# A change to a kernel

A Trainium2 kernel in raw Bass. Each change is traced through the code before it is run; then its result is given, and at the end why.

## The inputs

From the reference program:

~~~python
kernel_name = 'mk_early_fusion_d1_tok_img512_r4_4524a9'
~~~

The reference program's inputs, by name, type and shape:

~~~text
x: float32 [64, 3, 96, 96]
txt: float32 [64, 128, 128]
L0_tok_W_main: float32 [64, 768]
L0_tok_b_main: float32 [64]
L0_tok_W_sx: float32 [16, 768]
L0_tok_b_sx: float32 [16]
L0_tok_W_sy: float32 [16, 768]
L0_tok_b_sy: float32 [16]
L0_tok_ln_g: float32 [128]
L0_tok_ln_b: float32 [128]
L0_attn_Wqkv: float32 [384, 128]
L0_attn_bqkv: float32 [384]
L0_attn_Wproj: float32 [128, 128]
L0_attn_bproj: float32 [128]
L0_ffn_ln1_g: float32 [128]
L0_ffn_ln1_b: float32 [128]
L0_ffn_wq: float32 [128, 128]
L0_ffn_wk: float32 [128, 128]
L0_ffn_wv: float32 [128, 128]
L0_ffn_wo: float32 [128, 128]
L0_ffn_ln2_g: float32 [128]
L0_ffn_ln2_b: float32 [128]
L0_ffn_wr: float32 [128, 64]
L0_ffn_w1: float32 [64, 128, 512]
L0_ffn_b1: float32 [64, 512]
L0_ffn_w2: float32 [64, 512, 128]
L0_ffn_b2: float32 [64, 128]
~~~

## The kernel

This version passes the check below. Parts that the changes do not touch are left out, as marked.

~~~python
from contextlib import ExitStack
import concourse.bass as bass
from concourse import mybir
F32 = mybir.dt.float32
U32 = mybir.dt.uint32
BF16 = mybir.dt.bfloat16
ALU = mybir.AluOpType
ACT = mybir.ActivationFunctionType
AX = mybir.AxisListType
B = 64
NP = 6
IMG = 36
TXT = 128
N = IMG + TXT
H = 128
HALF = N // 2
NH = 8
HD = H // NH
E = 64
F = 512
FC = F // 128
CAP = 2 * (B * N * 2 // E)
SLOTS = E * CAP
ROW = H + 1
CHOICES = B * N * 2
SCALE = HD ** -0.5
EPS = 1e-5
# ... lines 28 to 35 stand in the diff
PARTS = ((0, SPLIT), (SPLIT, HALF))
def program(nc, x, txt, w_tok, b_tok, ln_g, ln_b, moves, ident_d, tri, rope, w_qk0, b_qk0, w_v0, b_v0,
            w_o0, w_qk1, one_row, w_v1, w_o1, g1, be1, g2, be2, w_r, w1, b1, w2, b2, out):
    with ExitStack() as ctx:
        def sb(name, shape, dt=F32):
            return ctx.enter_context(nc.sbuf_tensor(name, shape, dt))
# ... lines 42 to 48 stand in the diff
        ident = sb("ident", [128, 128])
        trif = sb("trif", [HALF, HALF])
        trib = sb("trib", [HALF, HALF], BF16)
        allb = sb("allb", [HALF, HALF], BF16)
        movem = sb("movem", [128, 4, 128])
        wtok = sb("wtok", [128, 6, 128])
        btok = sb("btok", [128, 1])
# ... lines 56 to 73 left out
        iota = sb("iota", [HALF, E])
        zeros = sb("zeros", [128, 2 * ROW])
        mhalf = sb("mhalf", [128, 8])
        b1c = sb("b1c", [128, E, FC])
        def two(name, shape, dt=F32):
            return [sb(f"{name}{p}", shape, dt) for p in range(2)]
# ... lines 80 to 85 left out
        x2 = two("x2", [HALF, 2, 2, ROW])
        ln = range(3)
# ... lines 88 to 93 left out
        rt = two("rt", [128, 8, N])
        qk = two("qk", [128, 4, N])
        qkb = two("qkb", [128, 4, N], BF16)
        keys = two("keys", [128, 4, 2, N])
        qm = two("qm", [128, 2, N])
        mx = two("mx", [HALF, 2, NH * 32])
# ... lines 100 to 106 stand in the diff
        oT = two("oT", [128, 2, N])
        lg = two("lg", [HALF, 2, E])
        v8 = two("v8", [HALF, 2, 8])
        i8 = two("i8", [HALF, 2, 8], U32)
        dif = two("dif", [HALF, 2])
        e2 = two("e2", [HALF, 2])
        ix = two("ix", [HALF, 2, 2])
        oh = two("oh", [HALF, 2, 2, E], BF16)
        ohs = two("ohs", [HALF, 2, E], BF16)
        before = two("before", [HALF, 2, E])
        taken = two("taken", [HALF, E])
# ... lines 118 to 120 left out
        mnp = two("mnp", [HALF, 2, 2])
        slf = two("slf", [HALF, 2, 2])
        scu = two("scu", [HALF, 2, 2], U32)
# ... lines 124 to 128 left out
        with ExitStack() as early:
# ... lines 130 to 135 left out
            gpad = sa("gpad", [128, GRP, 8, 8])
            tok = sa("tok", [2 * IMG, 8, H])
            tok2 = sa("tok2", [2 * IMG, 8, H])
            tstat = sa("tstat", [2 * IMG, 8, 6])
            tmv = sa("tmv", [2 * IMG, 8, 2])
# ... lines 141 to 157 stand in the diff
        tmpd = [f[:, 12 * H:16 * H].rearrange("p (t c) -> p t c", t=4) for f in flat]
        patch_consts_in = sem("patch_consts_in")
        consts_in = sem("consts_in")
        xs_in = [sem(f"xs_in{i}") for i in range(2)]
        memset_done = sem("memset_done")
        iota_done = sem("iota_done")
        tables_step = sem("tables_step")
        slots_zeroed = sem("slots_zeroed")
        choices_zeroed = sem("choices_zeroed")
        patch_rows = sem("patch_rows")
        patch_ps = sem("patch_ps")
        patch_sb = sem("patch_sb")
        emb_ps = sem("emb_ps")
        emb_sb = sem("emb_sb")
        tokT_ps = sem("tokT_ps")
        tokT_sb = sem("tokT_sb")
        tok_ps = sem("tok_ps")
# ... lines 175 to 189 stand in the diff
        xin_ready = sems("xin_ready")
        xh2_step = sems("xh2_step")
# ... lines 192 to 211 left out
        h_ready = sems("h_ready")
# ... lines 213 to 223 left out
        taken_ready = sem("taken_ready")
        cnt_read = sems("cnt_read")
        slot_step = sems("slot_step")
# ... lines 227 to 243 stand in the diff
        fin_out = [sem(f"fin_out{p}") for p in range(BUFS)]
        patch_consts = [
            (ident[:, :], ident_d), (movem[:, :, :], moves.rearrange("s p n -> p s n")),
            (wtok[:, :, :], w_tok.rearrange("(k p) n -> p k n", p=128)), (btok[:, :], b_tok),
            (lng[:, :], ln_g.broadcast_to([2 * IMG, H])), (lnb[:, :], ln_b.broadcast_to([2 * IMG, H])),
# ... lines 249 to 256 left out
        def c1(n):
            return n + 1
        def c2(n, a):
            return n * 2 + (a + 1)
# ... lines 261 to 264 left out
        def n2(it, p):
            return it * 2 + (p + 1)
        def settled(eng):
            eng.sem_inc(waits_passed, 1)
        R = [ps[:, 4 * p:4 * p + 4, :] for p in range(2)]
        def bank(p, b, rows, c0, c1):
            return ps[0:rows, 4 * p + b, c0:c1]
        def schedule(eng, half, tail):
            last = B // 2 - 1
# ... lines 274 to 284 left out
        def patch_order(eng, patches, tokens_of):
            last = B // GRP // 2 - 1
            patches(0, 0)
            with eng.Fori(0, last) as m:
                patches(m, 1)
                tokens_of(m, 0)
                patches(m + 1, 0)
                tokens_of(m, 1)
# ... lines 293 to 313 stand in the diff
        @block.sync
        def _(sp):
            for s in fin_out:
                sp.sem_inc(s, 32)
            for dst, src in patch_consts:
                sp.dma_start(dst, src).then_inc(patch_consts_in, 16)
# ... lines 320 to 326 left out
            for dst, src in consts:
                sp.dma_start(dst, src).then_inc(consts_in, 16)
            with sp.Fori(0, B // GRP // 2 - 1) as m:
                for i in range(2):
                    sp.wait_ge(patch_rows, n2(m, i) + 1)
                    load_patches(m + 1, i)
            def load_image(p, image):
                sp.dma_start(hin[p][0:IMG, 0, :], tokens[image, :, :].rearrange("o n c -> (o n) c")).then_inc(hin_in[p], 16)
# ... lines 335 to 338 left out
            sp.wait_ge(tok_out, 16 + 16)
            for p in range(2):
                load_image(p, bass.ds(p, 1))
            sp.wait_ge(tok_out, 16 * 4 + 16)
            with sp.Fori(0, B // 2 - 1) as n:
                for p in range(2):
# ... lines 345 to 384 stand in the diff
                    o = out.rearrange("b (t q) c -> q (b t) c", t=2)
                    for q0, q1 in PARTS:
                        sp.dma_start(o[q0:q1, bass.ds(it * 16 + 4 * p, 4), :], fin[p][q0:q1, :, :]).then_inc(fin_out[p], 16)
            for p in range(BUFS):
# ... lines 389 to 395 stand in the diff
                def turn_chunk(k):
                    if not (first(m) and i == 0):
                        pe.wait_ge(patch_sb, m * 12 + (6 * i + k))
                        pe.wait_ge(tok_sb, m * 2 + i)
                    elif k > 1:
                        pe.wait_ge(patch_sb, k)
# ... lines 402 to 404 left out
                    ins.then_inc(patch_ps, 1)
                pe.wait_ge(patch_rows, n2(m, i) + 1)
                turn_chunk(0)
                for k in range(6):
                    if k < 5:
                        turn_chunk(k + 1)
                    pe.wait_ge(patch_sb, m * 12 + (6 * i + k + 1) + 1)
# ... lines 412 to 526 left out
            def half(light, heavy, more=True):
                lp, la, lnum = light
                if heavy:
                    hp, ha, hn = heavy
# ... lines 531 to 585 left out
            def tail(n):
# ... lines 587 to 590 left out
                    logits(p, n)
                for p in range(2):
# ... lines 593 to 626 stand in the diff
                act.sem_inc(s, 1)
            act.wait_ge(memset_done, 1)
            act.wait_ge(patch_consts_in, 16 * len(patch_consts))
            with act.Fori(0, 2) as it:
                for i in range(2):
                    act.wait_ge(emb_ps, it * 2 + (i + 1) + 1)
                    act.wait_ge(tokT_ps, it * 2 + i + 1)
                    for j in range(NP):
                        ins = act.activation(gpad[:, :, 1:7, 1 + j],
                                             ps[:, 2 + j // 3, (j % 3) * ROWS:(j % 3 + 1) * ROWS].rearrange("p (b i) -> p b i", i=NP),
# ... lines 637 to 648 stand in the diff
                act.activation(pT[p][:, s, 4 * half:4 * half + 4, :].rearrange("p (b g) n -> p b (g n)", b=2),
                               R[p][0:HALF, 2 * half:2 * half + 2, 0:2 * N], ACT.Exp, scale=SCALE).then_inc(exp_done[p], 1)
            def copy_turned(p, a, n):
                act.wait_ge(xT_ps[p], c2(n, a))
# ... lines 653 to 657 left out
            def copy_rows(p, n):
                act.wait_ge(x2T_ps[p], c1(n))
                act.activation(x2T[p][:, :], bank(p, 1, 128, 0, N), ACT.Identity).then_inc(x2T_ready[p], 1)
            def copy_logits(p, n):
                act.wait_ge(lg_ps[p], c1(n))
# ... lines 663 to 668 left out
            def half(light, heavy, more=True):
                lp, la, lnum = light
                if heavy:
                    hp, ha, hn = heavy
# ... lines 673 to 703 left out
                elif more:
                    act.wait_ge(qk_roped[lp], c1(lnum))
# ... lines 706 to 708 left out
                if heavy and ha == 0 and not first(hn):
                    copy_logits(hp, hn - 1)
                    act.wait_ge(idx_ready[hp], c1(hn - 1))
                    act.activation(e2[hp][:, :], dif[hp][:, :], ACT.Exp).then_inc(e2_ready[hp], 1)
            def tail(n):
# ... lines 714 to 716 left out
                    copy_logits(p, n)
                for p in range(2):
# ... lines 719 to 733 stand in the diff
                    act.wait_ge(fin_ready, it * BUFS + (p + 1))
                    for q0, q1 in PARTS:
                        act.dma_start(yl[p][q0:q1, :, :, :], y[q0:q1, bass.ds(it * 16 + 4 * p, 4)]).then_inc(yl_in[p], 16)
        @block.gpsimd
        def _(pool):
            pool.memset(mhalf[:, :], -0.5)
            pool.iota(iota[:, :], [[1, E]], base=0, channel_multiplier=0, allow_small_or_imprecise_dtypes=True
                      ).then_inc(iota_done, 1)
            pool.wait_ge(iota_done, 1)
            settled(pool)
            for n, s in enumerate([tok_out, *ey_out]):
                pool.dma_start(scratch[n:n + 1, :], iota[0:1, :]).then_inc(s, 16)
            with pool.Fori(0, 4) as it:
# ... lines 747 to 769 stand in the diff
                pool.wait_ge(ve_ready[l][p], count)
# ... lines 771 to 777 stand in the diff
                pool.wait_ge(ve_ready[1][p], n * 2 + 1)
                pool.tensor_tensor(rs[1][p][:, :, 1], ve[1][p][:, :, 1], mhalf[0:HALF, 0:2], ALU.pow
                                   ).then_inc(rs_ready[1][p], 1)
            def normalize(l, p, n, src, out, done):
                pool.wait_ge(rs_ready[l][p], n * 2 + 2 if l == 1 else c1(n))
                settled(pool)
# ... lines 784 to 786 left out
                ins.then_inc(done[p], 1)
            def expert_rows(p, n):
                pool.wait_ge(h_ready[p], c2(n, 1))
# ... lines 790 to 794 left out
                pool.tensor_tensor(xh2[p][:, :, :], xh2[p][:, :, :], g2r[:, None, :].broadcast_to([HALF, 2, H]),
                                   ALU.mult).then_inc(xh2_step[p], 1)
                if not first(n):
                    pool.wait_ge(scat_out[p], n * 64)
                    settled(pool)
                pool.tensor_scalar(x2[p][:, :, :, H], x2[p][:, :, :, H], float(4 * N), None, ALU.add)
                pool.wait_ge(xh2_step[p], n * 2 + 2)
                pool.tensor_tensor(x2[p][:, :, :, 0:H], xh2[p][:, :, None, :].broadcast_to([HALF, 2, 2, H]),
# ... lines 803 to 813 stand in the diff
                lp, la, lnum = light
                next_image = heavy and heavy[1] == 1 and not (isinstance(heavy[2], int) and heavy[2] == B // 2 - 1)
# ... lines 816 to 824 left out
                else:
                    if more:
                        pool.wait_ge(rope_step[lp], lnum * 3 + 3)
                        pool.tensor_tensor(qk[lp][:, :, :], rt[lp][:, 0:4, :], rt[lp][:, 4:8, :], ALU.add
                                           ).then_inc(qk_roped[lp], 1)
                    if not first(lnum):
# ... lines 831 to 840 stand in the diff
                deviations(0, p, 0)
# ... lines 842 to 860 stand in the diff
            dve.memset(allb[:, :], 1.0)
            dve.memset(taken[0][:, :], 0.0).then_inc(taken_ready, 1)
            for p in range(2):
                dve.memset(bank(p, 0, 128, 2 * N, 32 * BLOCKS), 1.0)
                dve.memset(keys[p][:, :, :, :], 0.0)
# ... lines 866 to 868 left out
            def gather_patches(m, i):
                dve.wait_ge(xs_in[i], m * (16 * GRP) + 16 * GRP)
                dve.wait_ge(patch_ps, m * 12 + 6 * i + 1)
# ... lines 872 to 874 left out
                ins.then_inc(patch_rows, 1)
            def patches(m, i):
                for k in range(6):
                    dve.wait_ge(patch_ps, m * 12 + (6 * i + k + 1) + 1)
                    if k < 2:
                        dve.wait_ge(emb_ps, m * 2 + i + 1)
                    b = 6 * (k % 2)
                    dve.tensor_copy(xT[k % 2][:, :, :], ps[:, b:b + 2, 0:288]).then_inc(patch_sb, 1)
            def tokens_of(m, i, more=True):
                dve.wait_ge(tok_ps, m * 2 + (i + 1) + 1)
                dve.wait_ge(tok_out, m * 32 + (16 * i + 16))
                dve.tensor_copy(tok[:, :, :].rearrange("p (g q) c -> p g (q c)", g=2), ps[0:2 * IMG, 6:8, :]
                                ).then_inc(tok_sb, 1)
                dve.wait_ge(tok_sb, m * 2 + (i + 1) + 1)
# ... lines 889 to 892 left out
                settled(dve)
                for q in range(8):
                    ins = dve.bn_aggr(tmv[:, q, :], tstat[:, q, :])
# ... lines 896 to 902 stand in the diff
                ins.then_inc(tok_norm, 1)
            gather_patches(0, 0)
            def first_patches(m, i):
                patches(m, i)
                if first(m) and i == 0:
# ... lines 908 to 910 left out
            dve.tensor_copy(trib[:, :], trif[:, :]).then_inc(tables_step, 1)
            for g in range(4):
                dve.tensor_scalar(ropeb[:, g, :], ropet[:, g, :], bqk0[:, g:g + 1], None, ALU.mult)
                dve.tensor_scalar(rt[0][:, g, :], ropet[:, 4 + g, :], bqk0[:, 4 + g:5 + g], onerow[:, 0:1] if g >= 2 else 0.0,
                                  ALU.mult, ALU.add).then_inc(tables_step, 1)
            dve.wait_ge(tables_step, 5)
            dve.tensor_tensor(ropeb[:, :, :], ropeb[:, :, :], rt[0][:, 0:4, :], ALU.add).then_inc(tables_step, 1)
            dve.wait_ge(iota_done, 1)
# ... lines 919 to 930 stand in the diff
                    ins = dve.tensor_scalar(out[p][:, t, :], src[p][:, t, :], mv[l][p][:, t, 0:1], rs[l][p][:, t, c:c + 1],
                                            ALU.subtract, ALU.mult)
                ins.then_inc(done[p], 1)
            def add_residual(p, a, n):
                dve.wait_ge(y_ps[p], c2(n, a))
                if a == 1:
                    dve.wait_ge(xin_ready[p], c1(n))
                    if not first(n):
                        dve.wait_ge(resid_ready[p], c1(n - 1))
                        dve.wait_ge(xh2_step[p], n * 2)
                dve.tensor_tensor((h1 if a == 0 else xm)[p][:, :, :],
                                  bank(p, 2, HALF, 0, 2 * H).rearrange("p (t c) -> p t c", t=2),
                                  (hin if a == 0 else xin)[p][:, :, :], ALU.add).then_inc(h_ready[p], 1)
                dve.wait_ge(h_ready[p], c2(n, a))
# ... lines 945 to 950 left out
            def top_two(p, n):
# ... lines 952 to 969 left out
                dve.tensor_tensor(ohs[p][:, :, :], oh[p][:, :, 0, :], oh[p][:, :, 1, :], ALU.add).then_inc(ohs_ready[p], 1)
            def read_counts(p, n):
                dve.wait_ge(cnt_ps[p], c1(n))
# ... lines 973 to 977 left out
                dve.wait_ge(cnt_read[p], c1(n))
                dve.sem_inc(taken_ready, 1)
            def find_slots(p, n):
                dve.tensor_tensor(sel[p][:, :, :, :], before[p][:, :, None, :].broadcast_to([HALF, 2, 2, E]),
                                  oh[p][:, :, :, :], ALU.mult).then_inc(slot_step[p], 1)
                dve.wait_ge(slot_step[p], n * 7 + 1)
                dve.tensor_reduce(pos[p][:, :, :], sel[p][:, :, :, :], AX.X, ALU.add).then_inc(slot_step[p], 1)
                dve.wait_ge(slot_step[p], n * 7 + 2)
                dve.tensor_scalar(keep[p][:, :, :], pos[p][:, :, :], float(CAP), None, ALU.is_lt)
                dve.tensor_scalar(mnp[p][:, :, :], pos[p][:, :, :], float(CAP - 1), None, ALU.min).then_inc(slot_step[p], 1)
                dve.wait_ge(slot_step[p], n * 7 + 3)
                dve.scalar_tensor_tensor(slf[p][:, :, :], ix[p][:, :, :], float(CAP), mnp[p][:, :, :], ALU.mult, ALU.add)
                dve.tensor_scalar(off[p][:, :, :], keep[p][:, :, :], -BIG, BIG, ALU.mult, ALU.add).then_inc(slot_step[p], 1)
                dve.wait_ge(slot_step[p], n * 7 + 4)
                if not first(n):
                    dve.wait_ge(scat_out[p], n * 64)
                dve.tensor_tensor(scu[p][:, :, :], slf[p][:, :, :], off[p][:, :, :], ALU.add).then_inc(scu_ready[p], 1)
                dve.wait_ge(e2_ready[p], c1(n))
                dve.tensor_scalar(gt[p][:, :, 1], e2[p][:, :], 1.0, None, ALU.add).then_inc(slot_step[p], 1)
# ... lines 997 to 999 left out
                dve.tensor_tensor(gt[p][:, :, 1], gt[p][:, :, 0], e2[p][:, :], ALU.mult).then_inc(slot_step[p], 1)
                dve.wait_ge(slot_step[p], n * 7 + 7)
                dve.tensor_tensor(gate[:, bass.ds(n * 8 + 4 * p, 4)], gt[p][:, :, :].rearrange("p t k -> p (t k)"),
                                  keep[p][:, :, :].rearrange("p t k -> p (t k)"), ALU.mult).then_inc(gate_done[p], 1)
            def denominators(p, a, n):
                dve.wait_ge(o_ps[p], c2(n, a))
# ... lines 1006 to 1088 left out
                dve.wait_ge(hin_in[p], 48)
                statistics(0, p, 0, hin)
# ... lines 1091 to 1123 stand in the diff
                for p in range(BUFS):
                    dve.wait_ge(yl_in[p], it * 32 + 32)
                    dve.wait_ge(fin_out[p], it * 32 + 32)
                    for t in range(4):
                        ins = dve.scalar_tensor_tensor(tmpd[p][:, t, :], yl[p][:, t, 0, :],
                                                       gate[:, bass.ds(it * 32 + (8 * p + 2 * t), 1)],
                                                       resid[:, bass.ds(it * 16 + (4 * p + t), 1), :].rearrange("p o c -> p (o c)"),
                                                       ALU.mult, ALU.add)
                    ins.then_inc(fin_step, 1)
                    dve.wait_ge(fin_step, it * BUFS + (p + 1))
# ... lines 1134 to 1160 left out
    before = np.triu(np.ones((HALF, HALF), np.float32), 1)
# ... lines 1162 to 1212 left out
~~~

## The check

Each version is built for the chip and then run in the instruction-level simulator with its race detector on. The run must end, and the outputs must be finite and agree with the reference within bounds. A version can fail by a data race, a semaphore race, a deadlock, NaN or inf, wrong values, a read of memory that it has not written, or a refusal by the build. The simulator fills memory that was never written with NaN and refuses most reads of bytes that still belong to an earlier tile.

## Change 1, to the kernel above

~~~diff
--- before.py
+++ after.py
@@ -28,8 +28,10 @@
 GRP = 16
 BLOCKS = -(-2 * N // 32)
 ROWS = GRP * NP
-MAIN = CAP // 128
-TAIL = CAP - MAIN * 128
+STEPS = -(-CAP // 128)
+LASTROW = CAP - 128
+BLOCKS_MAX = (E + (CHOICES - 1) // 128 + 3) // 4 * 4
+RING = 4
 BIG = 65536.0
 BUFS = 4
 SPLIT = HALF // 16 * 16
@@ -42,7 +44,7 @@
         def sem(name):
             return ctx.enter_context(nc.semaphore(name))
         tokens = nc.dram_tensor("tokens", [B, IMG, H], F32).ap()
-        slots_x = nc.dram_tensor("slots_x", [SLOTS, ROW], F32).ap()
+        slots_x = nc.dram_tensor("slots_x", [SLOTS + 128, ROW], F32).ap()
         scratch = nc.dram_tensor("scratch", [8, E], F32).ap()
         choice_y = nc.dram_tensor("choice_y", [CHOICES, H], F32).ap()
         ps = ctx.enter_context(nc.psum_tensor("ps", [128, 8, 512], F32))
@@ -100,7 +102,18 @@
         va = two("va", [HALF, 2, NH, 32])
         big = two("big", [128, FC * CAP])
         pT = [b[0:HALF, :].rearrange("p (s h n) -> p s h n", s=2, h=NH) for b in big]
-        hT = [b[:, :].rearrange("p (f c) -> p f c", f=FC) for b in big]
+        cut = lambda b, o, n: big[b][:, o:o + n]
+        ex = [cut(0, i * ROW, ROW) for i in range(RING)]
+        eT = [cut(0, 516 + i * 128, 128) for i in range(2)]
+        hT = [cut(0, 772 + i * F, F).rearrange("p (f c) -> p f c", f=FC) for i in range(2)]
+        w1c = [k[:, :, :, :].rearrange("p j g n -> p (j g n)")[:, 0:F] for k in keys]
+        count64 = cut(0, 1796, BLOCKS_MAX)
+        ended = cut(0, 1796 + BLOCKS_MAX, BLOCKS_MAX)
+        ey = [cut(1, i * H, H) for i in range(RING)]
+        b2r = cut(1, RING * H, RING * H).rearrange("p (b h) -> p b h", h=H)
+        tab = cut(1, 2 * RING * H, 6 * BLOCKS_MAX).rearrange("p (t n) -> p t n", t=6)
+        chunk, expert = tab[0:1, 0, :], tab[0:1, 1, :]
+        row_u, bank_u, expert_u, wait_u = (tab[0:1, t, :].bitcast(U32) for t in range(2, 6))
         sums = two("sums", [128, BLOCKS, 32])
         inv = two("inv", [128, BLOCKS])
         rc = two("rc", [128, 32 * BLOCKS])
@@ -141,17 +154,13 @@
             tve = sa("tve", [2 * IMG, 8])
             trs = sa("trs", [2 * IMG, 8])
         spare = sb("spare", [128, 32 * H])
-        w1s = [spare[:, p * 1024:p * 1024 + F] for p in range(2)]
-        w2s = [spare[:, p * 1024 + F:p * 1024 + 2 * F].rearrange("p (f h) -> p f h", h=H) for p in range(2)]
-        b2s = [spare[:, 2048 + p * H:2048 + (p + 1) * H] for p in range(2)]
-        ex = [spare[:, 2304 + p * MAIN * ROW:2304 + (p + 1) * MAIN * ROW].rearrange("p (c h) -> p c h", h=ROW)
-              for p in range(2)]
-        ext = two("ext", [TAIL, ROW])
-        number = two("number", [128, MAIN + 1])
-        em = two("em", [128, MAIN + 1])
-        eu = two("eu", [128, MAIN + 1], U32)
-        eT = [k[:, :, :, :].rearrange("p j g n -> p (j g n)")[:, 0:CAP] for k in keys]
-        ey = [r[:, :, :].rearrange("p g n -> p (g n)")[:, 0:(MAIN + 1) * H].rearrange("p (c h) -> p c h", h=H) for r in rt]
+        wring = spare[:, :].rearrange("p (b w) -> p b w", b=RING)
+        eu = [sb(f"eu{p}", [128, 1], U32) for p in range(RING)]
+        number = [sb(f"number{p}", [128, 1]) for p in range(RING)]
+        own = sb("own", [E, 2 * E])
+        nblk = sb("nblk", [E, 4])
+        ringw = sb("ringw", [E, 2])
+        end_u = sb("end_u", [1, E], U32)
         flat = [b[0:HALF, :] for b in big] + [spare[0:HALF, p * 16 * H:(p + 1) * 16 * H] for p in range(2)]
         yl = [f[:, 0:8 * H].rearrange("p (t k c) -> p t k c", t=4, k=2) for f in flat]
         fin = [f[:, 8 * H:12 * H].rearrange("p (t c) -> p t c", t=4) for f in flat]
@@ -175,15 +184,13 @@
         tok_sb = sem("tok_sb")
         tok_stat = sem("tok_stat")
         tok_step = sem("tok_step")
-        tok_rs = sem("tok_rs")
         tok_norm = sem("tok_norm")
         tok_out = sem("tok_out")
         waits_passed = sem("waits_passed")
         def sems(name):
             return [sem(f"{name}{p}") for p in range(2)]
         hin_in = sems("hin_in")
-        stat_done = [sems(f"stat_done_{l}") for l in ln]
-        mv_ready = [sems(f"mv_ready_{l}") for l in ln]
+        stat_step = [sems(f"stat_step_{l}") for l in ln]
         ve_ready = [sems(f"ve_ready_{l}") for l in ln]
         rs_ready = [sems(f"rs_ready_{l}") for l in ln]
         xh_ready = sems("xh_ready")
@@ -227,17 +234,18 @@
         scu_ready = sems("scu_ready")
         gate_done = sems("gate_done")
         scat_out = sems("scat_out")
-        first_in = sems("first_in")
-        second_in = sems("second_in")
+        weights_in = sem("weights_in")
+        rows_in = [sem(f"rows_in{p}") for p in range(RING)]
+        number_done = sem("number_done")
+        table_step = sem("table_step")
+        table_ps = sem("table_ps")
         eT_ps = sem("eT_ps")
         eT_ready = sem("eT_ready")
         h_ps = sem("h_ps")
         gelu_done = sem("gelu_done")
         ey_ps = sem("ey_ps")
         ey_ready = sem("ey_ready")
-        em_ready = sem("em_ready")
-        rows_used = sem("rows_used")
-        ey_out = sems("ey_out")
+        ey_out = [sem(f"ey_out{p}") for p in range(RING)]
         yl_in = [sem(f"yl_in{p}") for p in range(BUFS)]
         fin_step = sem("fin_step")
         fin_ready = sem("fin_ready")
@@ -293,21 +301,24 @@
             patches(last, 1)
             tokens_of(last, 0, False)
             tokens_of(last, 1, False)
-        def expert_order(eng, turned, first_part, second_part):
-            last = E // 2 - 1
+        def block_order(eng, turned, first_part, second_part):
+            def step(m, p):
+                q, r = (p + 1) // RING, (p + 2) // RING
+                first_part(m + q, (p + 1) % RING)
+                turned(m + r, (p + 2) % RING)
+                second_part(m, p)
+            last = BLOCKS_MAX // RING - 1
             turned(0, 0)
             first_part(0, 0)
             turned(0, 1)
             with eng.Fori(0, last) as m:
-                first_part(m, 1)
-                turned(m + 1, 0)
-                second_part(m, 0)
-                first_part(m + 1, 0)
-                turned(m + 1, 1)
-                second_part(m, 1)
-            first_part(last, 1)
-            second_part(last, 0)
-            second_part(last, 1)
+                for p in range(RING):
+                    step(m, p)
+            step(last, 0)
+            step(last, 1)
+            first_part(last, 3)
+            second_part(last, 2)
+            second_part(last, 3)
         def first(n):
             return isinstance(n, int) and n == 0
         block = ctx.enter_context(nc.Block())
@@ -345,40 +356,22 @@
                     sp.wait_ge(h_ready[p], c2(n, 0))
                     load_image(p, bass.ds(n * 2 + (2 + p), 1))
             for p in range(2):
-                sp.wait_ge(scat_out[p], 64 * (B // 2))
-            def load_slots(p, e):
-                rows = slots_x.rearrange("(e s) h -> e s h", s=CAP)[e, :, :]
-                sp.dma_start(ex[p][:, :, :], rows[:, 0:MAIN * 128, :].rearrange("o (q c) h -> (o q) c h", c=MAIN)
-                             ).then_inc(first_in[p], 16)
-                sp.dma_start(ext[p][:, :], rows[:, MAIN * 128:CAP, :].rearrange("o q h -> (o q) h")
-                             ).then_inc(first_in[p], 16)
-            def load_first(p, e):
-                sp.dma_start(w1s[p][:, :], w1[e, :, :].rearrange("o h f -> (o h) f")).then_inc(first_in[p], 16)
-            def load_second(p, e):
-                sp.dma_start(w2s[p][:, :, :], w2[e, :, :].rearrange("o (q c) h -> (o q) c h", c=FC)).then_inc(second_in[p], 16)
-                sp.dma_start(b2s[p][:, :], b2[e, :].broadcast_to([128, H])).then_inc(second_in[p], 16)
-            for p in range(2):
-                load_slots(p, bass.ds(p, 1))
-                load_first(p, bass.ds(p, 1))
-                load_second(p, bass.ds(p, 1))
-            def follow(m, p):
-                sp.wait_ge(rows_used, n2(m, p))
-                load_slots(p, bass.ds(m * 2 + (2 + p), 1))
-                sp.wait_ge(h_ps, m * 8 + (4 * p + 4))
-                load_first(p, bass.ds(m * 2 + (2 + p), 1))
-            def follow_second(m, p):
-                sp.wait_ge(ey_ready, m * 2 + (p + 2))
-                load_second(p, bass.ds(m * 2 + (2 + p), 1))
-            last = E // 2 - 2
-            follow(0, 0)
-            with sp.Fori(0, last) as it:
-                follow(it, 1)
-                follow_second(it, 0)
-                follow(it + 1, 0)
-                follow_second(it, 1)
-            follow(last, 1)
-            follow_second(last, 0)
-            follow_second(last, 1)
+                sp.wait_ge(h_ready[p], c2(B // 2 - 1, 1))
+            def load_weights(m, b):
+                e = bass.ds(m * RING + b, 1)
+                sp.dma_start(wring[:, b, 0:F], w1[e, :, :].rearrange("o h f -> (o h) f")).then_inc(weights_in, 16)
+                sp.dma_start(wring[:, b, F:2 * F].rearrange("p (f h) -> p f h", h=H),
+                             w2[e, :, :].rearrange("o (q c) h -> (o q) c h", c=FC)).then_inc(weights_in, 16)
+                sp.dma_start(b2r[:, b, :], b2[e, :].broadcast_to([128, H])).then_inc(weights_in, 16)
+                sp.wait_ge(weights_in, m * (48 * RING) + 48 * (b + 1))
+            for b in range(RING):
+                load_weights(0, b)
+            sp.wait_ge(table_step, 13)
+            with sp.Fori(0, E // RING - 1) as m:
+                for b in range(RING):
+                    done = sp.value_load(end_u[0:1, bass.ds(m * RING + b, 1)], min_val=1, max_val=BLOCKS_MAX + 1)
+                    sp.wait_ge(ey_ps, done)
+                    load_weights(m + 1, b)
             with sp.Fori(0, B // 8) as it:
                 for p in range(BUFS):
                     sp.wait_ge(fin_ready, it * BUFS + (p + 1 + BUFS))
@@ -389,7 +382,7 @@
                 sp.wait_ge(fin_out[p], 32 * (B // 8) + 32)
         @block.tensor
         def _(pe):
-            for s in (tokT_ps, tok_ps, patch_ps, emb_ps,):
+            for s in (tokT_ps, tok_ps, patch_ps, emb_ps, ey_ps):
                 pe.sem_inc(s, 1)
             pe.wait_ge(patch_consts_in, 16 * len(patch_consts))
             def patches(m, i):
@@ -593,34 +586,37 @@
                     pe.wait_ge(lg_ready[p], c1(n))
                     counts(p, n)
             schedule(pe, half, tail)
+            def block_tables():
+                pe.wait_ge(table_step, 6)
+                pe.matmul(ps[0:E, 6, 0:1], own[:, E:2 * E], nblk[:, 2:3], start=True, stop=True)
+                pe.matmul(ps[0:1, 6, E:2 * E], nblk[:, 2:3], own[:, E:2 * E], start=True, stop=True).then_inc(table_ps, 1)
+                pe.wait_ge(table_step, 8)
+                pe.matmul(ps[0:1, 6, 0:BLOCKS_MAX], ringw[:, 0:1], ended[0:E, :], start=True, stop=True)
+                pe.matmul(ps[0:1, 6, BLOCKS_MAX:2 * BLOCKS_MAX], ringw[:, 1:2], ended[0:E, :], start=True, stop=True)
+                pe.matmul(ps[0:1, 7, 0:BLOCKS_MAX], nblk[:, 2:3], ended[0:E, :], start=True, stop=True).then_inc(table_ps, 1)
+                pe.wait_ge(table_step, 13)
+            block_tables()
             def turn_slots(m, p):
-                pe.wait_ge(first_in[p], m * 48 + 48)
-                pe.wait_ge(eT_ready, m * 2 + p + 1)
-                for c in range(MAIN):
-                    pe.transpose(ps[:, c // 4, (c % 4) * 128:(c % 4 + 1) * 128], ex[p][:, c, 0:H], ident[:, :])
-                pe.transpose(ps[:, 1, 128:128 + TAIL], ext[p][:, 0:H], ident[0:TAIL, 0:TAIL]).then_inc(eT_ps, 1)
+                pe.wait_ge(rows_in[p], m * 16 + 16)
+                pe.wait_ge(eT_ready, m * 4 + p + 1)
+                pe.transpose(ps[:, p % 2, 0:128], ex[p][:, 0:H], ident[:, :]).then_inc(eT_ps, 1)
             def first_product(m, p):
-                pe.wait_ge(eT_ready, n2(m, p) + 1)
+                pe.wait_ge(eT_ready, m * 4 + p + 3)
                 for f in range(FC):
-                    if not (first(m) and p == 0 and f == 0):
-                        pe.wait_ge(gelu_done, m * 8 + (4 * p + f))
-                    hp = 2 + 2 * (f % 2)
-                    for g in range(2):
-                        ins = pe.matmul(ps[:, hp + g, 0:CAP // 2], w1s[p][:, f:F:FC],
-                                        eT[p][:, g * (CAP // 2):(g + 1) * (CAP // 2)], start=True, stop=True)
-                    ins.then_inc(h_ps, 1)
+                    if not (first(m) and p == 0):
+                        pe.wait_ge(gelu_done, m * 16 + (4 * p + f - 3) + 1)
+                    pe.matmul(ps[:, 2 + f, 0:128], w1c[p % 2][:, f:F:FC], eT[p % 2][:, :], start=True, stop=True).then_inc(h_ps, 1)
             def second_product(m, p):
-                pe.wait_ge(second_in[p], m * 32 + 32)
-                pe.wait_ge(gelu_done, m * 8 + (4 * p + 4) + 1)
-                pe.wait_ge(ey_ready, m * 2 + p + 1)
-                for c in range(MAIN + 1):
-                    rows = 128 if c < MAIN else TAIL
-                    for f in range(FC):
-                        ins = pe.matmul(ps[0:rows, 6 + c // 4, (c % 4) * 128:(c % 4 + 1) * 128],
-                                        hT[p][:, f, c * 128:c * 128 + rows], w2s[p][:, f, :],
-                                        start=(f == 0), stop=(f == FC - 1))
+                b = pe.value_load(bank_u[:, bass.ds(m * RING + p, 1)], min_val=0, max_val=RING - 1)
+                pe.wait_ge(ey_ready, m * 4 + p + 1)
+                for f in range(FC):
+                    if f == 0:
+                        pe.wait_ge(gelu_done, m * 16 + (4 * p + 4) + 1)
+                    ins = pe.matmul(ps[:, 6 + p % 2, 0:128], hT[p % 2][:, f, :],
+                                    wring[:, bass.ds(b, 1), F + f * H:F + (f + 1) * H].rearrange("p o h -> p (o h)"),
+                                    start=(f == 0), stop=(f == FC - 1))
                 ins.then_inc(ey_ps, 1)
-            expert_order(pe, turn_slots, first_product, second_product)
+            block_order(pe, turn_slots, first_product, second_product)
         @block.scalar
         def _(act):
             for s in (emb_sb, tokT_sb, gelu_done,):
@@ -637,12 +633,13 @@
                                              ACT.Identity)
                     ins.then_inc(emb_sb, 1)
                     part = SLOTS // 128 // (B // GRP)
-                    act.dma_start(slots_x.rearrange("(q s w) h -> q s (w h)", q=128, w=2)[
+                    act.dma_start(slots_x[0:SLOTS, :].rearrange("(q s w) h -> q s (w h)", q=128, w=2)[
                         :, bass.ds((it * 2 + i) * (part // 2), part // 2), :],
                         zeros[:, None, :].broadcast_to([128, part // 2, 2 * ROW])).then_inc(slots_zeroed, 16)
                     act.wait_ge(tokT_ps, it * 2 + (i + 1) + 1)
                     act.wait_ge(tok_ps, it * 2 + i + 1)
                     act.activation(tokT[:, :, :], ps[:, 4:6, 0:288], ACT.Identity, bias=btok[:, 0:1]).then_inc(tokT_sb, 1)
+            act.dma_start(slots_x[SLOTS:SLOTS + 128, :], zeros[:, 0:ROW]).then_inc(slots_zeroed, 16)
             act.wait_ge(consts_in, 16 * len(consts))
             def exponentials(p, a, n, s, half):
                 act.wait_ge(st_ps[p], c8(n, a, s, half))
@@ -719,15 +716,30 @@
                     act.wait_ge(idx_ready[p], c1(n))
                     act.activation(e2[p][:, :], dif[p][:, :], ACT.Exp).then_inc(e2_ready[p], 1)
             schedule(act, half, tail)
+            def load_rows(m, p):
+                at = act.value_load(row_u[:, bass.ds(m * RING + p, 1)], min_val=0, max_val=SLOTS)
+                act.dma_start(ex[p][:, :], slots_x[bass.ds(at, 128), :]).then_inc(rows_in[p], 16)
+            act.wait_ge(table_step, 13)
+            act.wait_ge(slots_zeroed, 16 * (B // GRP) + 16)
+            for p in range(2):
+                act.wait_ge(scat_out[p], 64 * (B // 2))
+            for p in range(RING):
+                load_rows(0, p)
             def hidden(m, p):
+                e = act.value_load(expert_u[:, bass.ds(m * RING + p, 1)], min_val=0, max_val=E - 1)
                 for f in range(FC):
-                    act.wait_ge(h_ps, m * 8 + (4 * p + f + 1))
-                    act.activation(hT[p][:, f, :].rearrange("p (g n) -> p g n", g=2),
-                                   ps[:, 2 + 2 * (f % 2):4 + 2 * (f % 2), 0:CAP // 2], ACT.Gelu_apprx_tanh,
-                                   bias=b1c[:, bass.ds(m * 2 + p, 1), f]).then_inc(gelu_done, 1)
-            expert_order(act, lambda m, p: None, hidden, lambda m, p: None)
-            for p in range(2):
-                act.wait_ge(ey_out[p], 96 * (E // 2) + 16)
+                    act.wait_ge(h_ps, m * 16 + (4 * p + f + 1))
+                    if f == 0 and not (first(m) and p == 0):
+                        act.wait_ge(ey_ps, m * 4 + p)
+                    act.activation(hT[p % 2][:, f, :], ps[:, 2 + f, 0:128], ACT.Gelu_apprx_tanh,
+                                   bias=b1c[:, bass.ds(e, 1), f]).then_inc(gelu_done, 1)
+            def following_rows(m, p):
+                if not (isinstance(m, int) and m == BLOCKS_MAX // RING - 1):
+                    act.wait_ge(number_done, m * 4 + p + 1)
+                    load_rows(m + 1, p)
+            block_order(act, lambda m, p: None, hidden, following_rows)
+            for p in range(RING):
+                act.wait_ge(ey_out[p], 16 * (BLOCKS_MAX // RING) + 16)
             y = choice_y.rearrange("(t q k) c -> q t k c", q=HALF, k=2)
             with act.Fori(0, B // 8) as it:
                 for p in range(BUFS):
@@ -747,23 +759,23 @@
                 pool.wait_ge(tok_norm, it * 2 + 1)
                 settled(pool)
                 pool.tensor_scalar(tve[:, :], tmv[:, :, 1], EPS, None, ALU.add).then_inc(tok_step, 1)
-                pool.wait_ge(tok_step, it * 3 + 1)
-                pool.tensor_tensor(trs[:, :], tve[:, :], mhalf[0:2 * IMG, 0:8], ALU.pow).then_inc(tok_rs, 1)
+                pool.wait_ge(tok_step, it * 4 + 1)
+                pool.tensor_tensor(trs[:, :], tve[:, :], mhalf[0:2 * IMG, 0:8], ALU.pow).then_inc(tok_step, 1)
                 pool.wait_ge(tok_norm, it * 2 + 2)
                 settled(pool)
                 g = lng[:, None, :].broadcast_to([2 * IMG, 8, H])
                 b = lnb[:, None, :].broadcast_to([2 * IMG, 8, H])
                 pool.tensor_tensor(tok2[:, :, :], tok[:, :, :], g, ALU.mult).then_inc(tok_step, 1)
-                pool.wait_ge(tok_step, it * 3 + 2)
+                pool.wait_ge(tok_step, it * 4 + 3)
                 pool.tensor_tensor(tok[:, :, :], tok2[:, :, :], b, ALU.add).then_inc(tok_step, 1)
-                pool.wait_ge(tok_step, it * 3 + 3)
+                pool.wait_ge(tok_step, it * 4 + 4)
                 settled(pool)
                 pool.dma_start(tokens[bass.ds(it * GRP, GRP), :, :].rearrange("(q b) n c -> (b n) q c", b=2),
                                tok[:, :, :]).then_inc(tok_out, 16)
             pool.wait_ge(consts_in, 16 * len(consts))
             settled(pool)
             def deviations(l, p, n):
-                pool.wait_ge(mv_ready[l][p], c1(n))
+                pool.wait_ge(stat_step[l][p], n * 2 + 2)
                 settled(pool)
                 pool.tensor_scalar(ve[l][p][:, :, 0], mv[l][p][:, :, 1], EPS, None, ALU.add).then_inc(ve_ready[l][p], 1)
                 count = n * 2 + 2 if l == 1 else c1(n)
@@ -771,7 +783,7 @@
                 pool.tensor_tensor(rs[l][p][:, :, 0], ve[l][p][:, :, 0], mhalf[0:HALF, 0:2], ALU.pow
                                    ).then_inc(rs_ready[l][p], 1)
             def deviations_twice(p, n):
-                pool.wait_ge(mv_ready[1][p], c1(n))
+                pool.wait_ge(stat_step[1][p], n * 2 + 2)
                 settled(pool)
                 pool.tensor_scalar(ve[1][p][:, :, 1], mv[1][p][:, :, 1], 1.0 + EPS, EPS * EPS, ALU.mult, ALU.add
                                    ).then_inc(ve_ready[1][p], 1)
@@ -803,11 +815,11 @@
                                    be2r[:, None, None, :].broadcast_to([HALF, 2, 2, H]), ALU.add).then_inc(x2_ready[p], 1)
             def scatter(p, n):
                 pool.wait_ge(scu_ready[p], c1(n))
-                pool.wait_ge(slots_zeroed, 16 * (B // GRP))
+                pool.wait_ge(slots_zeroed, 16 * (B // GRP) + 16)
                 settled(pool)
                 for t in range(2):
                     for k in range(2):
-                        pool.indirect_dma_start(slots_x[:, :], bass.IndirectOffsetOnAxis(ap=scu[p][:, t, k:k + 1], axis=0),
+                        pool.indirect_dma_start(slots_x[0:SLOTS, :], bass.IndirectOffsetOnAxis(ap=scu[p][:, t, k:k + 1], axis=0),
                                                 x2[p][:, t, k, :], None, bounds_check=SLOTS - 1, oob_is_err=False
                                                 ).then_inc(scat_out[p], 16)
             def half(light, heavy, more=True):
@@ -831,10 +843,12 @@
                         expert_rows(lp, lnum - 1)
             def tail(n):
                 expert_rows(1, n)
+                pool.iota(count64[0:E, :], [[1, BLOCKS_MAX]], base=0, channel_multiplier=0,
+                          allow_small_or_imprecise_dtypes=True).then_inc(iota_done, 1)
                 for p in range(2):
                     scatter(p, n)
             for p in range(2):
-                pool.iota(x2[p][:, :, :, H], [[2 * HALF, 2], [1, 2]], base=2 * N * p + 1 - 4 * N, channel_multiplier=2,
+                pool.iota(x2[p][:, :, :, H], [[2 * HALF, 2], [1, 2]], base=2 * N * p - 4 * N - int(BIG), channel_multiplier=2,
                           allow_small_or_imprecise_dtypes=True).then_inc(iota_done, 1)
             pool.wait_ge(iota_done, 3)
             for p in range(2):
@@ -842,19 +856,19 @@
             schedule(pool, half, tail)
             pool.wait_ge(choices_zeroed, 16 * (B // 2))
             settled(pool)
-            with pool.Fori(0, E // 2) as it:
-                for p in range(2):
-                    pool.wait_ge(ey_ready, n2(it, p) + 1)
+            with pool.Fori(0, BLOCKS_MAX // RING) as it:
+                for p in range(RING):
+                    pool.wait_ge(ey_ready, it * RING + (p + 3))
                     settled(pool)
-                    for c in range(MAIN + 1):
-                        m = 128 if c < MAIN else TAIL
-                        pool.indirect_dma_start(choice_y[:, :], bass.IndirectOffsetOnAxis(ap=eu[p][0:m, c:c + 1], axis=0),
-                                                ey[p][0:m, c, :], None, bounds_check=CHOICES - 1, oob_is_err=False
-                                                ).then_inc(ey_out[p], 16)
+                    pool.indirect_dma_start(choice_y[:, :], bass.IndirectOffsetOnAxis(ap=eu[p][:, 0:1], axis=0),
+                                            ey[p][:, :], None, bounds_check=CHOICES - 1, oob_is_err=False
+                                            ).then_inc(ey_out[p], 16)
         @block.vector
         def _(dve):
-            for s in (patch_sb, tok_sb, patch_rows, eT_ready, ey_ready):
+            for s in (patch_sb, tok_sb, patch_rows):
                 dve.sem_inc(s, 1)
+            for s in (eT_ready, ey_ready):
+                dve.sem_inc(s, 2)
             dve.sem_inc(fin_ready, BUFS)
             dve.memset(zeros[:, :], 0.0)
             dve.memset(gpad[:, :, :, :], 0.0)
@@ -896,7 +910,7 @@
                 ins.then_inc(tok_norm, 1)
                 if more:
                     gather_patches(m + 1, i)
-                dve.wait_ge(tok_rs, m * 2 + (i + 1))
+                dve.wait_ge(tok_step, m * 8 + (4 * i + 2))
                 for q in range(8):
                     ins = dve.tensor_scalar(tok[:, q, :], tok[:, q, :], tmv[:, q, 0:1], trs[:, q:q + 1],
                                             ALU.subtract, ALU.mult)
@@ -919,12 +933,12 @@
             def statistics(l, p, n, src):
                 for t in range(2):
                     ins = dve.bn_stats(stat[l][p][:, t, :], src[p][:, t, :])
-                ins.then_inc(stat_done[l][p], 1)
-                dve.wait_ge(stat_done[l][p], c1(n))
+                ins.then_inc(stat_step[l][p], 1)
+                dve.wait_ge(stat_step[l][p], n * 2 + 1)
                 settled(dve)
                 for t in range(2):
                     ins = dve.bn_aggr(mv[l][p][:, t, :], stat[l][p][:, t, :])
-                ins.then_inc(mv_ready[l][p], 1)
+                ins.then_inc(stat_step[l][p], 1)
             def normalize(l, p, n, src, c, out, done):
                 dve.wait_ge(rs_ready[l][p], n * 2 + 1 if l == 1 else c1(n))
                 for t in range(2):
@@ -1091,33 +1105,62 @@
             for p in range(2):
                 normalize(0, p, 0, hin, 0, xh, xh_ready)
             schedule(dve, half, tail)
+            def block_tables():
+                dve.tensor_tensor(own[:, 0:E], taken[0][0:E, :], ident[0:E, 0:E], ALU.mult)
+                dve.tensor_tensor(own[:, E:2 * E], trif[0:E, 0:E], ident[0:E, 0:E], ALU.add)
+                dve.memset(ringw[:, 0:1], 1.0)
+                dve.tensor_reduce(nblk[:, 3:4], ident[0:E, RING - 1:E:RING], AX.X, ALU.add).then_inc(table_step, 1)
+                dve.wait_ge(table_step, 1)
+                dve.tensor_scalar(ringw[:, 1:2], nblk[:, 3:4], -float(RING), 1.0, ALU.mult, ALU.add)
+                dve.tensor_reduce(nblk[:, 0:1], own[:, 0:E], AX.X, ALU.add).then_inc(table_step, 1)
+                dve.wait_ge(table_step, 2)
+                dve.tensor_scalar(nblk[:, 1:2], nblk[:, 0:1], 1.0 / 128, None, ALU.mult).then_inc(table_step, 1)
+                dve.wait_ge(table_step, 3)
+                dve.tensor_scalar(own[:, 0:STEPS - 1], iota[0:E, 1:STEPS], nblk[:, 1:2], None, ALU.is_lt
+                                  ).then_inc(table_step, 1)
+                dve.wait_ge(table_step, 4)
+                dve.tensor_reduce(nblk[:, 3:4], own[:, 0:STEPS - 1], AX.X, ALU.add).then_inc(table_step, 1)
+                dve.wait_ge(table_step, 5)
+                dve.tensor_scalar(nblk[:, 2:3], nblk[:, 3:4], 1.0, None, ALU.add).then_inc(table_step, 1)
+                dve.wait_ge(table_ps, 1)
+                dve.tensor_copy(nblk[:, 3:4], ps[0:E, 6, 0:1]).then_inc(table_step, 1)
+                dve.tensor_scalar(end_u[:, :], ps[0:1, 6, E:2 * E], 1.0, None, ALU.add)
+                dve.wait_ge(iota_done, 4)
+                dve.wait_ge(table_step, 7)
+                dve.tensor_scalar(ended[0:E, :], count64[0:E, :], nblk[:, 3:4], None, ALU.is_ge).then_inc(table_step, 1)
+                dve.wait_ge(table_ps, 2)
+                past, turn_of, begun = ps[0:1, 6, 0:BLOCKS_MAX], ps[0:1, 6, BLOCKS_MAX:2 * BLOCKS_MAX], ps[0:1, 7, 0:BLOCKS_MAX]
+                dve.tensor_tensor(chunk, count64[0:1, :], begun, ALU.subtract).then_inc(table_step, 1)
+                dve.tensor_scalar(expert, past, float(E - 1), None, ALU.min).then_inc(table_step, 1)
+                dve.tensor_scalar(expert_u, past, float(E - 1), None, ALU.min)
+                dve.tensor_copy(bank_u, turn_of)
+                dve.wait_ge(table_step, 10)
+                dve.tensor_scalar(wait_u, expert, 48.0, 48.0, ALU.mult, ALU.add)
+                dve.tensor_scalar(chunk, chunk, 128.0, float(LASTROW), ALU.mult, ALU.min).then_inc(table_step, 1)
+                dve.wait_ge(table_step, 11)
+                dve.scalar_tensor_tensor(chunk, past, float(CAP), chunk, ALU.mult, ALU.add).then_inc(table_step, 1)
+                dve.wait_ge(table_step, 12)
+                dve.tensor_scalar(row_u, chunk, float(SLOTS), None, ALU.min).then_inc(table_step, 1)
+            block_tables()
             def copy_slots(m, p):
-                dve.wait_ge(eT_ps, n2(m, p))
-                dve.tensor_copy(eT[p][:, 0:512], ps[:, 0, :])
-                dve.tensor_copy(eT[p][:, 512:CAP], ps[:, 1, 0:CAP - 512]).then_inc(eT_ready, 1)
-                dve.wait_ge(first_in[p], m * 48 + 48)
-                dve.tensor_copy(number[p][:, 0:MAIN], ex[p][:, :, H])
-                dve.tensor_copy(number[p][0:TAIL, MAIN:], ext[p][:, H:]).then_inc(rows_used, 1)
-            def destinations(m, p):
-                dve.wait_ge(rows_used, n2(m, p))
-                dve.wait_ge(ey_out[p], m * 96 + 16)
-                dve.tensor_scalar(em[p][:, 0:MAIN], number[p][:, 0:MAIN], 0.5, BIG, ALU.is_lt, ALU.mult)
-                dve.tensor_scalar(em[p][0:TAIL, MAIN:], number[p][0:TAIL, MAIN:], 0.5, BIG, ALU.is_lt, ALU.mult
-                                  ).then_inc(em_ready, 1)
-                dve.wait_ge(em_ready, n2(m, p))
-                dve.scalar_tensor_tensor(eu[p][:, 0:MAIN], number[p][:, 0:MAIN], -1.0, em[p][:, 0:MAIN], ALU.add, ALU.add)
-                dve.scalar_tensor_tensor(eu[p][0:TAIL, MAIN:], number[p][0:TAIL, MAIN:], -1.0, em[p][0:TAIL, MAIN:],
-                                         ALU.add, ALU.add)
+                loaded = dve.value_load(wait_u[:, bass.ds(m * RING + p, 1)], min_val=48, max_val=48 * E)
+                b = dve.value_load(bank_u[:, bass.ds(m * RING + p, 1)], min_val=0, max_val=RING - 1)
+                dve.wait_ge(weights_in, loaded)
+                if not (first(m) and p < 2):
+                    dve.wait_ge(h_ps, m * 16 + (4 * p - 4))
+                dve.tensor_copy(w1c[p % 2], wring[:, bass.ds(b, 1), 0:F].rearrange("p o f -> p (o f)"))
+                dve.wait_ge(eT_ps, m * 4 + p + 1)
+                dve.tensor_copy(eT[p % 2][:, :], ps[:, p % 2, 0:128]).then_inc(eT_ready, 1)
+                dve.tensor_copy(number[p][:, :], ex[p][:, H:ROW]).then_inc(number_done, 1)
             def results(m, p):
-                dve.wait_ge(ey_ps, n2(m, p))
-                dve.wait_ge(second_in[p], m * 32 + 32)
-                bb = b2s[p][:, None, :]
-                dve.tensor_tensor(ey[p][:, 0:4, :], ps[:, 6, :].rearrange("p (c h) -> p c h", c=4),
-                                  bb.broadcast_to([128, 4, H]), ALU.add)
-                dve.tensor_tensor(ey[p][:, 4, :], ps[:, 7, 0:H], b2s[p][:, :], ALU.add)
-                dve.tensor_tensor(ey[p][0:TAIL, 5, :], ps[0:TAIL, 7, H:2 * H], b2s[p][0:TAIL, :], ALU.add
-                                  ).then_inc(ey_ready, 1)
-            expert_order(dve, copy_slots, destinations, results)
+                b = dve.value_load(bank_u[:, bass.ds(m * RING + p, 1)], min_val=0, max_val=RING - 1)
+                dve.wait_ge(number_done, m * 4 + p + 1)
+                dve.wait_ge(ey_out[p], m * 16 + 16)
+                dve.tensor_scalar(eu[p][:, :], number[p][:, :], BIG, None, ALU.add)
+                dve.wait_ge(ey_ps, m * 4 + p + 2)
+                dve.tensor_tensor(ey[p][:, :], ps[:, 6 + p % 2, 0:128], b2r[:, bass.ds(b, 1), :].rearrange("p o h -> p (o h)"),
+                                  ALU.add).then_inc(ey_ready, 1)
+            block_order(dve, copy_slots, lambda m, p: None, results)
             for p in range(2):
                 dve.wait_ge(gate_done[p], B // 2)
             with dve.Fori(0, B // 8) as it:
~~~

### Trace

1. Hunks in order.
- Constants: STEPS, LASTROW, BLOCKS_MAX and RING replace MAIN and TAIL.
- `slots_x` gains 128 rows.
- `big[0]` is carved into ex, eT, hT, count64 and ended. `big[1]` holds ey, b2r and tab. `keys` holds w1c.
- `spare` becomes `wring`; eu and number become RING buffers of one column each; own, nblk, ringw and end_u are new.
- Semaphores: stat_step and a four-count tok_step, weights_in, rows_in, number_done, table_step, table_ps and four ey_out.
- `block_order` replaces `expert_order`.
- SP streams weights by expert. PE builds tables in banks 6 and 7, transposes into 0 and 1, writes the hidden product to 2..5 and the result to 6 and 7.
- ACT zeros the extra rows, loads slot rows and runs the Gelu. Pool changes its tok and deviation waits, adds an iota and scatters 228 blocks.
- DVE builds the tables, copies weights and slots, and adds b2.

2. Sizes. CAP = 2*328 = 656, SLOTS = 41984, STEPS = 6, LASTROW = 528. BLOCKS_MAX = (64+163+3)//4*4 = 228, or 57 rounds of 4. `big` has 2624 columns. ex ends at 516, eT at 772, hT at 1796, count64 at 2024 and ended at 2252. In `big[1]`, ey ends at 512, b2r at 1024 and tab at 2392. wring fills 4*1024 = 4096. Everything fits.

3. Are the tables right? `trif + ident` is 1 for k <= m, so the first matmul gives inclusive ends. nblk is 1 plus the number of thresholds 1..5 below count/128, at most 6. ended[k,n] = n >= end[k]. ringw's second column is 1, 1, 1, -3, so turn_of is past mod 4. Chunk 5 starts at min(640,528) = 528 and stops at 656. Surplus blocks have past = 64, row SLOTS, and read the zeroed rows. Total blocks never exceed 227. The values are right.

4. Are table steps counted correctly? Steps 1..6 reach nblk, 7 is the PSUM copy, 8 ended, 9 chunk, 10 expert, 11 to 13 chunk, chunk and row_u. The `end_u` read of bank 6 precedes step 8 on DVE, and PE overwrites bank 6 only after `table_step, 8`. DVE loads wait_u and bank_u itself in `copy_slots(0, 0)`: both were issued before step 11's increment, and `dve.wait_ge(table_step, 12)` is passed first. The concern about the sequencer reading ahead of the datapath closes there. iota_done reaches 4 with the tail iota.

5. Choice numbers. The column starts at 2*N*p - 4N - 65536 and gains 4N before each scatter, so a filled row holds index - 65536 and an empty row 0. `number + BIG` gives the index or 65536, which exceeds CHOICES-1 and is dropped. fp32 is exact here.

6. tok_step makes four increments per trip: tve 4t+1, trs 4t+2, tok2 4t+3, tok 4t+4. DVE waits m*8+4i+2, which is 4t+2. stat_step makes two: DVE waits 2n+1 and Pool 2n+2. slots_zeroed reaches 4*16+16 = 80, as awaited.

7. Pipeline by block n. PE turn n waits eT_ready >= n+1 (starts at 2, so block n-2 is copied). First product n waits n+3. The DVE w1c copy waits h_ps >= 4n-4, which is block n-2 finished. Gelu waits ey_ps >= n, block n-2's second product, as ey_ps starts at 1. Second product n waits ey_ready >= n+1, results of n-2. For n = 2 these are 3, 5, 4, 2 and 3. For n = 227, ey_ready must be 228 and is 2+226. No cycle shows: DVE's copy for n+2 needs an expert at most two past block n's, whose bank was released by an expert that ended before n.

8. Row ring. `following_rows` waits `number_done, m*4+p+1`. That increment comes after DVE waited eT_ps, so both readers of `ex[p]` are done. Trips with m = 56 as an int load nothing. `ey_out[p]` waits m*16+16, with 16 from the scratch DMA, so ey and eu reuse is covered.

9. Initial weight loads. SP waits both last h_ready values, so the pT reads under b2r in `big[1]` and the early buffers under spare are over. Each load waits its own 48, so DVE's `weights_in` wait at a multiple of 48 means whole experts.

10. Who reads a weight bank last, and what does SP wait for? SP runs `done = sp.value_load(end_u[...])`, `sp.wait_ge(ey_ps, done)`, `load_weights(m + 1, b)`. Bank b has three parts: w1 (read by DVE into w1c), w2 (read by PE's second product) and `b2r[:, b, :]` (read by DVE in `results`). end_u is end+1. The expert's last block is n = end-1, and its second product raises ey_ps to 1+(n+1) = end+1. So SP passes as soon as PE finishes that block. w1 was copied before the first product, and w2 is finished by that very increment. Both are safe.

11. b2r is different. `results(m, p)` runs `dve.wait_ge(ey_ps, m * 4 + p + 2)`, for that block n+2 = end+1, the same value SP waits for. Only afterwards does `dve.tensor_tensor(ey[p], ps[...], b2r[:, bass.ds(b, 1), :] ...)` read the bank. Take expert 0 with three blocks: end 3, end_u 4. PE raises ey_ps to 4; DVE then reads b2r bank 0 for block 2, while SP issues w1, w2 and `sp.dma_start(b2r[:, b, :], b2[e, :]...)` for expert 4 into bank 0.

12. Can another edge order them? The DVE read is followed by ey_ready, which SP never awaits in the new text; the removed `follow_second` waited `ey_ready` before reloading b2s. The wait at the end of load_weights concerns DMAs only. An earlier bank's wait cannot help, since it names an earlier expert's ey_ps. The DMA's own latency usually puts its write after the short DVE read, so values may come out right, but latency is not an order. The Trainium skill's big-picture page says engines synchronise only through semaphores. This write after read recurs for experts 0 to 59 whatever the routing.

13. Remaining places. After the loop ACT waits every ey_out before yl overwrites big and spare, which covers ey_ready and all PE reads. The overlap of chunks 4 and 5 writes equal values, and only for an expert with over 640 rows. Operands look legal: one PSUM input each, no Pool PSUM access, matmuls within one bank.

14. Weighing. The table arithmetic, ring counts and aliases hold. The b2r reload is unordered with the bias add of each expert's last block, on every schedule. The forecast is a data race on b2r, reported at the first reuse of a bank. The remaining doubt is whether the detector records this write after read when the DMA lands later in time.

Verdict before the run: it fails with a data race (chance of passing: 14 in 100).

### Result

The version failed with a data race.

~~~text
RaceCondition: Single-core race (core 0)
WRITE(big1) without proper synchronization with prior op READ(big1) which is DVE instruction #4176, but this WRITE is only synchronized with DVE instructions through #4168. The current op is SDMA packets on HWDGE queue of SP (qSPDynamicHW) engines 0,1,2,3,4,5,6,7,8,9,10,11,12,13,14,15 (#293 on engine 0).
Prior Instruction I-5278 : DVE TensorTensor out=[dt.float32@big1_set+128:[[2624, 128], [1, 128]]] in=[dt.float32@ps_set+3584:[[4096, 128], [1, 128]], dt.float32@big1_set:R[DVE_tmp_5285][[2624, 128], [1, 128]]] op=AluOpType.add  update:S[ey_ready]++1
Current Instruction I-261 :  SP DMACopy out=[dt.float32@big1_set+512:[[2624, 128], [1, 128]], R64[SP_bcreg0_lo:SP_bcreg0_hi]] in=[dt.float32@in_b2_set:R[SP_tmp_259][[0, 128], [1, 128]], R64[SP_bcreg0_lo:SP_bcreg0_hi]] queue=qSPDynamicHW mode=Copy oob_is_err=True cce_op=AluOpType.bypass single_packet=False ant_dge_precooked=True  update:S[weights_in]+=16
~~~

## Trying a fix

Step 11 found this. DVE #4176 is the bias add of `results`, reading `b2r` in `big1`; SP's I-261 reloads `big1` from column 512, ordered only after DVE #4168. SP must wait for that add's own `ey_ready` increment, which reaches end+2.

~~~diff
--- before.py
+++ after.py
@@ -370,6 +370,6 @@
             with sp.Fori(0, E // RING - 1) as m:
                 for b in range(RING):
-                    done = sp.value_load(end_u[0:1, bass.ds(m * RING + b, 1)], min_val=1, max_val=BLOCKS_MAX + 1)
-                    sp.wait_ge(ey_ps, done)
+                    done = sp.value_load(end_u[0:1, bass.ds(m * RING + b, 1)], min_val=1, max_val=BLOCKS_MAX + 2)
+                    sp.wait_ge(ey_ready, done)
                     load_weights(m + 1, b)
             with sp.Fori(0, B // 8) as it:
@@ -1125,5 +1125,5 @@
                 dve.wait_ge(table_ps, 1)
                 dve.tensor_copy(nblk[:, 3:4], ps[0:E, 6, 0:1]).then_inc(table_step, 1)
-                dve.tensor_scalar(end_u[:, :], ps[0:1, 6, E:2 * E], 1.0, None, ALU.add)
+                dve.tensor_scalar(end_u[:, :], ps[0:1, 6, E:2 * E], 2.0, None, ALU.add)
                 dve.wait_ge(iota_done, 4)
                 dve.wait_ge(table_step, 7)
~~~

`ey_ready` starts at 2, so the results of block end-1 raise it to end+2, now held in `end_u`. That add follows the w1 copy and its own `ey_ps` wait, so all three bank parts are free. No cycle arises: copying block n+2 needs at latest the results of block n-2, which DVE issues earlier. The remaining risk is a second fault hidden behind the first, in later reuses or in the closing phase. Chance of passing: 86 in 100.

The patched version failed with a data race.

~~~text
RaceCondition: Single-core race (core 0)
WRITE(choice_y) without proper synchronization with prior op WRITE(choice_y) that updates ey_out3 to 80, but this WRITE only waited on ey_out3 >= 64. Both are SDMA packets (numbered per (queue, engine) ring, over the whole run, in the order their producers registered them): prior is packet #280 on SWDGE queue 0 (qPoolDynamic) engine 4; current is packet #281 on SWDGE queue 0 (qPoolDynamic) engine 0: different SDMA engines of one queue, and nothing but a waited semaphore orders packets across engines. Remedy: wait the earlier DMA's semaphore before issuing the later one, or keep every packet of [cut]
[cut]
~~~

### A second try, on top of the first

The first fault is gone; this one hid behind it. The prior scatter lifts `ey_out3` to 80: the initial 16 plus four blocks, so block 15. The 64 belongs to the current scatter: `results(3, 3)` waited for it. Step 13 excused the fault: `LASTROW` clamps chunk 5 to row 528, inside chunk 4's 512 to 639, so an expert with over 640 rows writes some choices twice. Row 528 is partition 16, then partition 0; by the Trainium skill's DMA page those fall on engines 4 and 0, matching the message. Block 16 is thus likely the current one; the rest is cut. Equal values do not order writes. Pool must await block n-1's scatter before issuing block n's; that keeps the tables and 128-row blocks.

~~~diff
--- before.py
+++ after.py
@@ -860,4 +860,5 @@
                 for p in range(RING):
                     pool.wait_ge(ey_ready, it * RING + (p + 3))
+                    pool.wait_ge(ey_out[(p + RING - 1) % RING], it * 16 + (32 if p > 0 else 16))
                     settled(pool)
                     pool.indirect_dma_start(choice_y[:, :], bass.IndirectOffsetOnAxis(ap=eu[p][:, 0:1], axis=0),
~~~

Every scatter to `choice_y` now starts after the preceding one has fully landed. For p = 0 the count is it * 16 + 16, met at first by the scratch DMA; otherwise it * 16 + 32. Both name scatters already issued, so no deadlock arises, and each awaited semaphore is raised next only after the wait. The remaining risk is a third fault hidden in the later blocks or the closing combination. Chance of passing: 85 in 100.

The patched version passed the check.

The run confirms both waits together. The SP wait alone removed the first message; the Pool wait was never run without it, and nothing was run on a chip. That the two scatters were chunks 4 and 5 of one expert is inferred from the counts and engines in the cut message. Both faults are cured. The Pool wait adds more order than needed: "Pool must await block n-1's scatter" is false for disjoint rows, since only chunks 4 and 5 of one expert overlap. Dropping the repeated rows should also do. Given up is the overlap of successive scatters in flight.

## Why change 1 failed

A ring slot may be reloaded only after the last reader of each of its parts has finished. Before the change, the `ey_ready` wait in `follow_second` gave `b2s` that order; `ey_ps` says only that PE is done. As step 12 says, engines synchronise only through semaphores. A chip could therefore add the wrong expert's bias, though DMA latency may hide it; not run.

The second rule is for writes. Two DMAs that write the same rows need an order between them, and a wait on the first one's full completion count gives it. The Trainium skill's DMA page says that nothing orders DMAs across the engines; within one ring, too, a write is not ordered after an earlier write. The old chunks of an expert were disjoint, so their scatters named different choices and needed no order. The clamp to `LASTROW` made them overlap, and the waits on `ey_out` in `results` cover only the block four places back, not the preceding one. On a chip the two writes carry the same choice's result, so the values may agree either way; the order is still missing.

The trace in hindsight. The forecast was right about `b2r`. Steps 10 to 12 decided it: w1 and w2 are protected by the `ey_ps` count, while the bias is read after that count. Step 11's "expert 0 with three blocks" was only an example: the reported read is of a block with p = 1, and two blocks for expert 0 would fit it. Step 9 rests on left-out attention lines. The result settles step 14's doubt whether the detector records this write after read. Step 13 saw the overlap of chunks 4 and 5 and passed it because it "writes equal values". That gives no order between the two scatters, and the first try's run stopped on two unordered writes to `choice_y`.

To carry over. When a change merges several weights into one ring slot released by one semaphore, list each part's last reader and check that the count is raised after the latest of them, here the bias add and not the matmul. When it clamps a last chunk back into the one before, order the two writes or drop the repeated rows, even where the values are equal.
